# Context-value hi/lo split in cross-attention: share of low parts between GpSimd and VectorE, with the order of the probability residuals

A Trainium2 kernel in raw Bass, reviewed for correctness before it was run.

## The reference

~~~python
import numpy as np
import jax
import jax.numpy as jnp
def _softmax(x, axis=-1):
    return jax.nn.softmax(x, axis=axis)
def _gelu(x):
    return jax.nn.gelu(x, approximate=True)
def _silu(x):
    return jax.nn.silu(x)
def _sigmoid(x):
    return jax.nn.sigmoid(x)
def _layernorm(x, axis=-1, eps=1e-05):
    m = jnp.mean(x, axis=axis, keepdims=True)
    v = jnp.var(x, axis=axis, keepdims=True)
    return (x - m) / jnp.sqrt(v + eps)
def _scatter_add(tgt, idx, src, axis=0):
    return tgt.at[idx].add(src)
def _segment_sum(src, seg, n):
    return jax.ops.segment_sum(src, seg, n)
kernel_name = 'mk_perceiver_d1_seqx_r4_c975f2'
def setup_inputs(seed: int=0):
    np.random.seed(seed)
    _w = jnp.asarray
    def _rec_inputs():
        import jax
        import jax.numpy as jnp
        _rk = jax.random.key(seed)
        x = -0.0003929 + 0.9999 * jax.random.normal(jax.random.fold_in(_rk, 1), (1, 256, 256), jnp.float32)
        _lenS = 256 - jax.random.randint(jax.random.fold_in(_rk, 7), (1,), 0, max(1, 256 // 4) + 1, jnp.int32)
        _lenS2 = 4096 - jax.random.randint(jax.random.fold_in(_rk, 8), (1,), 0, max(1, 4096 // 4) + 1, jnp.int32)
        _ctx_1024P = jax.random.normal(jax.random.fold_in(_rk, 11), (1, 16, 256), jnp.float32)
        _ctx_1024c = jax.random.dirichlet(jax.random.fold_in(_rk, 511), 0.3 * jnp.ones((16,), jnp.float32), (1, 4096))
        _ctx_1024t = jnp.einsum('bsk,bkd->bsd', _ctx_1024c, _ctx_1024P)
        _ctx_1024t = _ctx_1024t * jax.lax.rsqrt(jnp.mean(jnp.square(_ctx_1024t)) + 1e-12) * 0.953939
        ctx_1024 = 2.81802e-05 + 1.00001 * (_ctx_1024t + 0.3 * jax.random.normal(jax.random.fold_in(_rk, 611), (1, 4096, 256), jnp.float32))
        return (x, ctx_1024)
    x, ctx_1024 = _rec_inputs()
    def _L0_xattn_setup():
        import jax, jax.numpy as jnp
        import numpy as np
        B, SQ, SV, D = (8, 512, 512, 256)
        key = jax.random.key(seed)
        kq, kv = jax.random.split(key)
        query = jax.random.normal(kq, (B, SQ, D), dtype=jnp.float32)
        value = jax.random.normal(kv, (B, SV, D), dtype=jnp.float32)
        return {'query': query, 'value': value}
    _L0_xattn_all = _L0_xattn_setup()
    _L0_xattn_in = {k: v for k, v in _L0_xattn_all.items() if k in ()}
    del _L0_xattn_all
    def _L0_attn_setup():
        import math
        import jax, jax.numpy as jnp
        import numpy as np
        N_EMBD = 256
        N_HEAD = 16
        HEAD_DIM = N_EMBD // N_HEAD
        def alibi_slopes(n_heads):
            start = 2.0 ** (-2.0 ** (-(math.log2(n_heads) - 3)))
            return np.array([start * start ** i for i in range(n_heads)], dtype=np.float32)
        key = jax.random.key(seed)
        k1, k2, k3 = jax.random.split(key, 3)
        B, T, C = (2, 512, N_EMBD)
        x = jax.random.normal(k1, (B, T, C), dtype=jnp.float32)
        w_attn = jax.random.normal(k2, (3 * C, C), dtype=jnp.float32) * (1.0 / math.sqrt(C))
        w_proj = jax.random.normal(k3, (C, C), dtype=jnp.float32) * (1.0 / math.sqrt(C))
        return {'x': x, 'w_attn': w_attn, 'w_proj': w_proj}
    _L0_attn_all = _L0_attn_setup()
    _L0_attn_in = {k: v for k, v in _L0_attn_all.items() if k in ('w_attn', 'w_proj')}
    del _L0_attn_all
    def _L0_ffn_setup():
        import jax, jax.numpy as jnp
        import numpy as np
        B, T, C, H, E = (4, 512, 256, 512, 8)
        CAPACITY_FACTOR = 1.0
        key = jax.random.key(seed)
        ks = jax.random.split(key, 5)
        scale = 0.02
        return {'x': jax.random.normal(ks[0], (B, T, C), dtype=jnp.float32), 'Wg': jax.random.normal(ks[1], (E, C), dtype=jnp.float32) * scale, 'W1': jax.random.normal(ks[2], (E, H, C), dtype=jnp.float32) * scale, 'W2': jax.random.normal(ks[3], (E, C, H), dtype=jnp.float32) * scale, 'W3': jax.random.normal(ks[4], (E, H, C), dtype=jnp.float32) * scale}
    _L0_ffn_all = _L0_ffn_setup()
    _L0_ffn_in = {k: v for k, v in _L0_ffn_all.items() if k in ('Wg', 'W1', 'W2', 'W3')}
    del _L0_ffn_all
    return {'x': x, 'ctx_1024': ctx_1024, 'L0_attn_w_attn': _L0_attn_in['w_attn'], 'L0_attn_w_proj': _L0_attn_in['w_proj'], 'L0_ffn_Wg': _L0_ffn_in['Wg'], 'L0_ffn_W1': _L0_ffn_in['W1'], 'L0_ffn_W2': _L0_ffn_in['W2'], 'L0_ffn_W3': _L0_ffn_in['W3']}
def reference(x, ctx_1024, L0_attn_w_attn, L0_attn_w_proj, L0_ffn_Wg, L0_ffn_W1, L0_ffn_W2, L0_ffn_W3):
    import jax
    import jax.numpy as jnp
    def _L0_xattn_ref(query, value):
        import jax, jax.numpy as jnp
        import numpy as np
        B, SQ, SV, D = (8, 512, 512, 256)
        scores = jnp.einsum('bqd,bkd->bqk', query, value)
        distribution = jax.nn.softmax(scores, axis=-1)
        attention = jnp.einsum('bqk,bkd->bqd', distribution, value)
        return attention
    def _L0_attn_ref(x, w_attn, w_proj):
        import math
        import jax, jax.numpy as jnp
        import numpy as np
        N_EMBD = 256
        N_HEAD = 16
        HEAD_DIM = N_EMBD // N_HEAD
        def alibi_slopes(n_heads):
            start = 2.0 ** (-2.0 ** (-(math.log2(n_heads) - 3)))
            return np.array([start * start ** i for i in range(n_heads)], dtype=np.float32)
        B, T, C = x.shape
        H, D = (N_HEAD, HEAD_DIM)
        qkv = x @ w_attn.T
        q, k, v = jnp.split(qkv, 3, axis=-1)
        q = q.reshape(B, T, H, D).transpose(0, 2, 1, 3)
        k = k.reshape(B, T, H, D).transpose(0, 2, 1, 3)
        v = v.reshape(B, T, H, D).transpose(0, 2, 1, 3)
        att = jnp.einsum('bhqd,bhkd->bhqk', q, k) * (1.0 / math.sqrt(D))
        pos = jnp.arange(T)
        rel = pos[None, :] - pos[:, None]
        slopes = jnp.asarray(alibi_slopes(H))[:, None, None]
        causal = rel <= 0
        bias = jnp.where(causal, slopes * rel, -jnp.inf)
        att = att + bias[None]
        att = jax.nn.softmax(att, axis=-1)
        y = jnp.einsum('bhqk,bhkd->bhqd', att, v)
        y = y.transpose(0, 2, 1, 3).reshape(B, T, C)
        return y @ w_proj.T
    def _L0_ffn_ref(x, Wg, W1, W2, W3):
        import jax, jax.numpy as jnp
        import numpy as np
        B, T, C, H, E = (4, 512, 256, 512, 8)
        CAPACITY_FACTOR = 1.0
        b, t, c = x.shape
        e = Wg.shape[0]
        n = b * t
        capacity = max(1, int(CAPACITY_FACTOR * n / e))
        x_flat = x.reshape(n, c)
        scores = (x_flat @ Wg.T).T
        top_vals, token_idx = jax.lax.top_k(scores, capacity)
        token_w = jax.nn.softmax(top_vals, axis=-1)
        xg = x_flat[token_idx]
        h = jax.nn.silu(jnp.einsum('eic,ehc->eih', xg, W1)) * jnp.einsum('eic,ehc->eih', xg, W3)
        y = jnp.einsum('eih,ech->eic', h, W2) * token_w[..., None]
        out = jnp.zeros_like(x_flat).at[token_idx.reshape(-1)].add(y.reshape(-1, c))
        return out.reshape(b, t, c)
    x = x + _L0_xattn_ref(_layernorm(x, axis=-1), ctx_1024)
    x = x + _L0_attn_ref(_layernorm(x, axis=-1), L0_attn_w_attn, L0_attn_w_proj)
    x = x + _L0_ffn_ref(_layernorm(x, axis=-1), L0_ffn_Wg, L0_ffn_W1, L0_ffn_W2, L0_ffn_W3)
    return x
_drawn_inputs = setup_inputs
def setup_inputs(seed=0):
    import zlib
    import numpy as np
    out = dict(_drawn_inputs(seed))
    spreads = {}
    factors = {'L0_ffn_Wg': 8.0, 'L0_ffn_W1': 8.0, 'L0_ffn_W2': 8.0, 'L0_ffn_W3': 8.0}
    for name, (base, spread) in spreads.items():
        noise = np.random.default_rng([zlib.crc32(name.encode()), seed]).standard_normal(out[name].shape)
        drawn = base * np.exp(spread * noise) if base else spread * noise
        out[name] = jnp.asarray(drawn.astype(out[name].dtype))
    for name, factor in factors.items():
        out[name] = (out[name] * factor).astype(out[name].dtype)
    return out
~~~

## The kernel before

This version passed the check below.

Parts that the change does not touch are left out, as marked.

~~~python
import math
from contextlib import ExitStack
import concourse.bass as bass
import concourse.mybir as mybir
FP32 = mybir.dt.float32
FP32R = mybir.dt.float32r
ALU = mybir.AluOpType
ACT = mybir.ActivationFunctionType
AX = mybir.AxisListType
P = 128
T, C, S = 256, 256, 4096
TB, KC = T // P, C // P
CH = 512
NCH = S // CH
NT = CH // P
NH, HD = 16, 16
NG = NH // 4
HPT = P // HD
NO = NH // HPT
E, H, CAP = 8, 512, 32
KH = H // P
EG = E // 4
EPS = 1e-5
MASKED = -1e30
TAKEN = -3e38
SLOPES = [2.0 ** (-0.5 * (h + 1)) for h in range(NH)]
WARM_BEFORE_NORM_0 = 9
WARM_BEFORE_NORM_2 = 8
WARM_PER_ROUND = 4
S_TILES = [(i, b) for i in range(NCH - 3) for b in range(TB)] + [(i, b) for b in range(TB) for i in range(NCH - 3, NCH)]
P_TILES = [(0, 0), (1, 0)] + [t for i in range(2, NCH) for t in ((i, 0), (i - 2, 1))] + [(NCH - 2, 1), (NCH - 1, 1)]
S_AT = {t: n for n, t in enumerate(S_TILES)}
P_AT = {t: n for n, t in enumerate(P_TILES)}
SB, PB, KB = 4, 3, 4
POOL_V_LO = 2
def units(n):
    g, kind = n // 3, n % 3
    return (g, 0, range(0, 4), P) if kind == 0 else (g, 1, range(2 * kind - 2, 2 * kind), 2 * P)
NU = 3 * NG
VECTOR_COPIES = (0, 3, 6, 8, 9)
def build(nc, x, ctx_t, ctx_v, w_qkv, w_proj, w_gate, w_up, w_down, out):
    es = ExitStack()
    with es:
        def sem(name):
            return es.enter_context(nc.semaphore(name))
        cursor = [(nc.sbuf_base + 63) // 64 * 64]
        def at(name, shape, offset, dtype=FP32):
            return nc.alloc_sbuf_tensor_at(name, shape, dtype, offset=offset)
        def region(size):
            first = cursor[0]
            cursor[0] += (size * 4 + 63) // 64 * 64
            return first
        def sb(name, shape, dtype=FP32):
            return at(name, shape, region(math.prod(shape[1:])), dtype)
        x_sb = sb("x_sb", [P, TB, C])
        wqkv_sb = sb("wqkv_sb", [P, KC, 3 * C])
        wproj_sb = sb("wproj_sb", [P, NO, C])
        wg_sb = sb("wg_sb", [P, KC, E])
        ident = sb("ident", [P, P])
        power = sb("power", [P, 1])
        headmask = sb("headmask", [P, HPT])
        slot_no = sb("slot_no", [P, CAP])
        ones_row = sb("ones_row", [E, T])
        stats = sb("stats", [P, TB, 6])
        meanvar = sb("meanvar", [P, TB, 2])
        vareps = sb("vareps", [P, TB])
        rstd = sb("rstd", [P, TB])
        xn = sb("xn", [P, TB, C])
        xnT = sb("xnT", [P, KC, T])
        chunkneg = sb("chunkneg", [P, TB, NCH])
        negmax = sb("negmax", [P, TB])
        rdenom = sb("rdenom", [P, TB])
        q_hi = sb("q_hi", [P, KC, T], FP32R)
        q_lo = sb("q_lo", [P, KC, T], FP32R)
        up_first = region(4 * 2 * KC * H)
        wup_lo = at("wup_lo", [P, 4, 2, KC, H], up_first)
        v_in = at("v_in", [P, NCH, NT, C], up_first)
        v_lo = at("v_lo", [P, NCH, NT, C], up_first, FP32R)
        up_last = region(4 * 2 * KC * H)
        wup_hi = at("wup_hi", [P, 4, 2, KC, H], up_last)
        scores_sb = at("scores_sb", [P, TB, NCH, CH], up_last)
        wup_of = [wup_lo, wup_hi]
        down = region(E * KH * C)
        wdn_sb = at("wdn_sb", [P, E, KH, C], down)
        k_in = at("k_in", [P, KB, KC, CH], down)
        k_lo = at("k_lo", [P, KB, KC, CH], down, FP32R)
        k_hi = at("k_hi", [P, KB, KC, CH], down + KB * KC * CH * 4, FP32R)
        split_probs = region(2 * PB * CH)
        p_hi = at("p_hi", [P, PB, NT, P], split_probs, FP32R)
        p_lo = at("p_lo", [P, PB, NT, P], split_probs + PB * CH * 4, FP32R)
        room = region(NCH * NT * (C + 2))
        v_hi = at("v_hi", [P, NCH, NT, C + 2], room, FP32R)
        over_v_first = room
        over_v = [over_v_first]
        def carve(name, shape, region_at):
            first = region_at[0]
            region_at[0] += (math.prod(shape[1:]) * 4 + 63) // 64 * 64
            return at(name, shape, first)
        kM = carve("kM", [P, NH, T], over_v)
        k_plain = carve("k_plain", [P, 2, T], over_v)
        q_T = carve("q_T", [P, 2, T], over_v)
        aprobs = carve("aprobs", [P, 3, 512], over_v)
        biased = carve("biased", [P, 3, 512], over_v)
        assert over_v[0] <= room + NCH * NT * (C + 2) * 4
        room = region(NH * 3 * P)
        bias = at("bias", [P, NH, 3 * P], room)
        over_bias = [room]
        over_bias_end = cursor[0]
        aprobsT = sb("aprobsT", [P, 2, 4, 3, P])
        y_T = sb("y_T", [P, NO, T])
        UW = 32 * NH // 2
        vpad = sb("vpad", [P, TB, 2 * (UW + HD)])
        v_slots = [vpad[:, b].rearrange("p (u n) -> p u n", u=2)[:, :, 0:UW].rearrange(
            "p u (m d) -> p u m d", d=32)[:, :, :, 0:HD] for b in range(TB)]
        nmax = sb("nmax", [P, NU, 4])
        asum = sb("asum", [P, NO, TB, 4, 2])
        rsum = sb("rsum", [P, NO, TB, HPT])
        rwide = sb("rwide", [P, TB, HPT, HD])
        r_T = at("r_T", [P, NO, T], split_probs + PB * CH * 4)
        over_v = [over_v_first]
        rel = sb("rel", [P, 3 * P])
        scores = carve("scores", [E, T], over_v)
        work = carve("work", [E, T], over_v)
        expd = carve("expd", [E, T], over_v)
        taken = carve("taken", [E, T], over_v)
        place = carve("place", [E, 2, T], over_v)
        top = sb("top", [E, CAP])
        negtop = sb("negtop", [E, 1])
        wsum = sb("wsum", [E, 1])
        pw = sb("pw", [P, TB * E])
        xn_hi, xn_lo = (q[:, :, :].rearrange("p k t -> p (k t)").rearrange("p (b c) -> p b c", b=TB)
                        for q in (q_hi, q_lo))
        onehot = p_hi[:, 0].rearrange("p n q -> p (n q)").rearrange("p (b n) -> p b n", b=TB)
        weighted = carve("weighted", [P, TB, E * CAP], over_bias)
        scatter = carve("scatter", [P, EG, TB, P], over_bias)
        xg_T = carve("xg_T", [P, KC, E * CAP], over_bias)
        act = carve("act", [P, EG, H], over_bias)
        h_T = carve("h_T", [P, EG, KH, P], over_bias)
        y_e = carve("y_e", [P, EG, C], over_bias)
        x_out = carve("x_out", [P, TB, C], over_bias)
        assert over_bias[0] <= over_bias_end
        assert cursor[0] <= 229368, cursor[0]
        banks = [es.enter_context(nc.psum_tensor(f"bank{i}", [P, 512], FP32)) for i in range(8)]
        s_bank, t_bank, o_bank = banks[0:4], [banks[4], banks[5], banks[0]], banks[6:8]
        ln_ps = [banks[2 + b][:, 0:C].rearrange("p (k t) -> p k t", k=KC) for b in range(TB)]
        k_ps, q_ps = ([banks[i][:, 0:C].rearrange("p (m t) -> p m t", m=2) for i in pair] for pair in ((1, 6), (0, 5)))
        v_ps = [banks[i][:, 0:C] for i in (4, 3)]
        as_bank = [banks[0], banks[1], banks[6]]
        at_bank = [banks[7], banks[2]]
        y_ps, r_ps = ([bank[:, at:at + P] for bank in banks[4:6]] for at in (0, P))
        proj_ps = [banks[3][:, 0:C], banks[0][:, 0:C]]
        router_ps = banks[0][0:E, 0:T]
        place_ps = [banks[1][:, 0:TB * E], banks[4][:, 0:TB * E]]
        xg_ps = [banks[3][:, 0:E * CAP], banks[2][:, 0:E * CAP]]
        scatter_ps = banks[0][:, :].rearrange("p (g b t) -> p g b t", g=EG, b=TB)
        up_ps = [[banks[4], banks[5]], [banks[6], banks[7]]]
        hT_ps = [banks[1], banks[0]]
        down_ps = [banks[2][:, 0:C], banks[3][:, 0:C]]
        moe_ps = [banks[4][:, 0:C], banks[5][:, 0:C]]
        x_loaded = sem("x_loaded")
        k_loaded = [sem(f"k_loaded{j}") for j in range(KB)]
        v_loaded = [sem(f"v_loaded{j}") for j in range(NCH)]
        wqkv_loaded = sem("wqkv_loaded")
        wproj_loaded = sem("wproj_loaded")
        wg_loaded = sem("wg_loaded")
# ... lines 166 to 190 left out
        probsT_in_psum = sem("probsT_in_psum")
        p_hi_ready = sem("p_hi_ready")
        p_lo_ready = sem("p_lo_ready")
        values_ready = sem("values_ready")
        qkv_in_psum = sem("qkv_in_psum")
        q_ready = sem("q_ready")
        k_plain_ready = sem("k_plain_ready")
        vpad_ready = sem("vpad_ready")
        rel_step = sem("rel_step")
        rel_ready = sem("rel_ready")
        bias_ready = sem("bias_ready")
        vzero_ready = sem("vzero_ready")
        kM_ready = [sem(f"kM_ready{g}") for g in range(NG)]
        rwide_ready = sem("rwide_ready")
        ascores_ready = sem("ascores_ready")
        biased_ready = sem("biased_ready")
        aprobs_ready = sem("aprobs_ready")
        aprobsT_in_psum = sem("aprobsT_in_psum")
        aprobsT_ready = [sem(f"aprobsT{i}_ready") for i in range(3)]
        y_in_psum = sem("y_in_psum")
        y_T_ready = sem("y_T_ready")
        proj_ready = sem("proj_ready")
        router_in_psum = sem("router_in_psum")
        scores_kept = sem("scores_kept")
        round_ready = sem("round_ready")
        xn_hi_ready = sem("xn_hi_ready")
        xn_lo_ready = sem("xn_lo_ready")
        expd_ready = sem("expd_ready")
        place_ready = sem("place_ready")
        weight_ready = sem("weight_ready")
        wsum_ready = sem("wsum_ready")
        place_in_psum = sem("place_in_psum")
        pw_ready = sem("pw_ready")
        onehot_ready = sem("onehot_ready")
        weighted_ready = sem("weighted_ready")
        xg_in_psum = sem("xg_in_psum")
        xg0_ready = sem("xg0_ready")
        xg1_ready = sem("xg1_ready")
        scatter_in_psum = sem("scatter_in_psum")
        scatter_ready = sem("scatter_ready")
        gate_in_psum = sem("gate_in_psum")
        up_in_psum = sem("up_in_psum")
        silu_ready = sem("silu_ready")
        act_ready = sem("act_ready")
        hT_in_psum = sem("hT_in_psum")
        hT_ready = sem("hT_ready")
        down_in_psum = sem("down_in_psum")
        y_e_ready = sem("y_e_ready")
        moe_in_psum = sem("moe_in_psum")
        x_final = sem("x_final")
        def transposed(n):
            g, b, heads, keys = units(n)
            to = aprobsT[:, g % 2, heads[0]:heads[-1] + 1]
            if b == 0:
                return to[:, :, 0], at_bank[n % 2][:, :].rearrange("p (h q) -> p h q", h=4)
            return to[:, :, 1:3], at_bank[n % 2][:, :].rearrange("p (h m q) -> p h m q", h=2, m=2)
        block = es.enter_context(nc.Block())
        @block.sync
        def _(sync):
            sync.dma_start(x_sb[:, :, :], x).then_inc(x_loaded, 16)
            for i in range(KB):
                sync.dma_start(k_in[:, i], ctx_t[i]).then_inc(k_loaded[i], 16)
            for i in range(KB, NCH):
                sync.wait_ge(scores_in_psum, S_AT[i - KB, 1] + 1)
                sync.dma_start(k_in[:, i % KB], ctx_t[i]).then_inc(k_loaded[i % KB], 16)
                sync.dma_start(v_in[:, i - KB], ctx_v[i - KB]).then_inc(v_loaded[i - KB], 16)
            for i in range(NCH - KB, NCH):
                sync.dma_start(v_in[:, i], ctx_v[i]).then_inc(v_loaded[i], 16)
            sync.dma_start(wqkv_sb[:, :, :], w_qkv).then_inc(wqkv_loaded, 16)
            sync.dma_start(wproj_sb[:, :, :], w_proj).then_inc(wproj_loaded, 16)
            sync.dma_start(wg_sb[:, :, :], w_gate).then_inc(wg_loaded, 16)
            sync.wait_ge(scores_in_psum, TB * NCH)
            for g in range(EG):
                sync.dma_start(wdn_sb[:, 4 * g:4 * g + 4], w_down[:, 4 * g:4 * g + 4]).then_inc(wdn_loaded[g], 16)
            sync.wait_ge(probsT_in_psum, TB * NCH)
            sync.dma_start(wup_hi[:, :, :, :, :], w_up[:, 4:8]).then_inc(wup_loaded[1], 16)
            sync.wait_ge(values_ready, TB * NCH)
            sync.dma_start(wup_lo[:, :, :, :, :], w_up[:, 0:4]).then_inc(wup_loaded[0], 16)
            for b in range(TB):
                sync.wait_ge(x_final, b + 1)
                sync.dma_start(out[:, b], x_out[:, b]).then_inc(out_stored, 16)
            sync.wait_ge(out_stored, 16 * TB)
        @block.gpsimd
        def _(pool):
            nc.gpsimd.memset(ident[:, :], 0.0).then_inc(const_step, 1)
            nc.gpsimd.memset(power[:, :], -0.5).then_inc(power_ready, 1)
            pool.wait_ge(const_step, 1)
            nc.gpsimd.affine_select(out=ident[:, :], in_=ident[:, :], compare_op=ALU.not_equal, fill=1.0, base=0,
                                    pattern=[[-1, P]], channel_multiplier=1).then_inc(ident_ready, 1)
            def rstd_of(n, b):
                pool.wait_ge(vareps_ready, TB * n + b + 1)
                nc.gpsimd.tensor_tensor(rstd[:, b:b + 1], vareps[:, b:b + 1], power[:, :],
                                        ALU.pow).then_inc(rstd_ready, 1)
            pool.wait_ge(power_ready, 1)
            for b in range(TB):
                rstd_of(0, b)
            nc.gpsimd.iota(rel[:, 0:2 * P], pattern=[[1, 2 * P]], base=-P, channel_multiplier=-1,
                           allow_small_or_imprecise_dtypes=True).then_inc(rel_step, 1)
            nc.gpsimd.iota(rel[:, 2 * P:], pattern=[[1, P]], base=0, channel_multiplier=-1,
                           allow_small_or_imprecise_dtypes=True).then_inc(rel_step, 1)
            pool.wait_ge(rel_step, 2)
            nc.gpsimd.affine_select(out=rel[:, 0:2 * P], in_=rel[:, 0:2 * P], compare_op=ALU.is_ge, fill=MASKED,
                                    base=P, pattern=[[-1, 2 * P]], channel_multiplier=1).then_inc(rel_ready, 1)
            nc.gpsimd.affine_select(out=rel[:, 2 * P:], in_=rel[:, 2 * P:], compare_op=ALU.is_ge, fill=MASKED,
                                    base=0, pattern=[[-1, P]], channel_multiplier=1).then_inc(rel_ready, 1)
            nc.gpsimd.memset(headmask[:, :], 1.0).then_inc(const_step, 1)
            nc.gpsimd.memset(ones_row[:, :], 1.0).then_inc(consts_ready, 1)
            nc.gpsimd.iota(slot_no[:, :], pattern=[[1, CAP]], base=1, channel_multiplier=0,
                           allow_small_or_imprecise_dtypes=True).then_inc(consts_ready, 1)
            pool.wait_ge(const_step, 2)
            nc.gpsimd.affine_select(out=headmask[:, :], in_=headmask[:, :], compare_op=ALU.is_ge, fill=0.0, base=0,
                                    pattern=[[-HD, HPT]], channel_multiplier=1).then_inc(const_step, 1)
            pool.wait_ge(const_step, 3)
            nc.gpsimd.affine_select(out=headmask[:, :], in_=headmask[:, :], compare_op=ALU.is_ge, fill=0.0,
                                    base=HD - 1, pattern=[[HD, HPT]],
                                    channel_multiplier=-1).then_inc(consts_ready, 1)
            nc.gpsimd.memset(vpad[:, :, :], 0.0).then_inc(vzero_ready, 1)
            nc.gpsimd.memset(v_hi[:, :, :, C:C + 1].bitcast(FP32), 1.0).then_inc(v_ones_ready, 1)
            nc.gpsimd.memset(v_hi[:, :, :, C + 1:C + 2].bitcast(FP32), 0.0).then_inc(v_ones_ready, 1)
            def bias_heads(first, end):
                for h in range(first, end):
                    nc.gpsimd.tensor_scalar(bias[:, h], rel[:, :], SLOPES[h], None, ALU.mult).then_inc(bias_ready, 1)
            def split_v_hi(i):
                pool.wait_ge(v_loaded[i], 16)
                nc.gpsimd.tensor_copy(v_hi[:, i, :, 0:C], v_in[:, i]).then_inc(v_hi_ready, 1)
            def split_v_lo(i):
                pool.wait_ge(v_hi_ready, i + 1)
                nc.gpsimd.tensor_tensor(v_lo[:, i], v_in[:, i], v_hi[:, i, :, 0:C].bitcast(FP32),
                                        ALU.subtract).then_inc(v_lo_ready, 1)
            pool.wait_ge(rel_ready, 2)
            bias_heads(0, 2)
            for i in range(POOL_V_LO):
                split_v_hi(i)
                split_v_lo(i)
            for i in range(POOL_V_LO, NCH):
                split_v_hi(i)
                bias_heads(2 * i - 2, 2 * i)
            bias_heads(2 * NCH - 2, NH)
            for b in range(TB):
                rstd_of(1, b)
            pool.wait_ge(consts_ready, 3)
            for g in (1, 3):
                for b in range(TB):
                    pool.wait_ge(k_plain_ready, b + 1)
                    cols = slice(b * P, (b + 1) * P)
                    for h in range(4 * g, 4 * g + 4):
                        nc.gpsimd.tensor_scalar(kM[:, h, cols], k_plain[:, h // HPT, cols],
                                                headmask[:, h % HPT:h % HPT + 1], None,
                                                ALU.mult).then_inc(kM_ready[g], 1)
            for b in range(TB):
                rstd_of(2, b)
            pool.wait_ge(xn_hi_ready, 1)
            nc.gpsimd.tensor_tensor(xn_lo, xn[:, :, :], xn_hi.bitcast(FP32), ALU.subtract).then_inc(xn_lo_ready, 1)
            pool.wait_ge(onehot_ready, TB)
            pool.wait_ge(pw_ready, 1)
            nc.gpsimd.tensor_tensor(weighted[:, :, :].rearrange("p b (e j) -> p (b e) j", j=CAP),
                                    onehot.rearrange("p b (e j) -> p (b e) j", j=CAP).bitcast(FP32),
                                    pw[:, :].unsqueeze(2).to_broadcast([P, TB * E, CAP]),
                                    ALU.mult).then_inc(weighted_ready, 1)
        @block.vector
        def _(dve):
            steps = [0]
            def step(ins):
                steps[0] += 1
                ins.then_inc(dve_step, 1)
                dve.wait_ge(dve_step, steps[0])
            def norm_stats(b):
                step(nc.vector.bn_stats(stats[:, b], x_sb[:, b]))
                step(nc.vector.bn_aggr(meanvar[:, b], stats[:, b]))
                nc.vector.tensor_scalar(vareps[:, b:b + 1], meanvar[:, b, 1:2], EPS, None,
                                        ALU.add).then_inc(vareps_ready, 1)
            def norm_apply(n, b):
                dve.wait_ge(rstd_ready, TB * n + b + 1)
                nc.vector.tensor_scalar(xn[:, b], x_sb[:, b], meanvar[:, b, 0:1], rstd[:, b:b + 1], ALU.subtract,
                                        ALU.mult).then_inc(xn_ready, 1)
            dve.wait_ge(x_loaded, 16)
            for b in range(TB):
                norm_stats(b)
            for b in range(TB):
                norm_apply(0, b)
            dve.wait_ge(k_hi_ready, 1)
            for k in range(KC):
                nc.vector.tensor_tensor(k_lo[:, 0, k], k_in[:, 0, k], k_hi[:, 0, k].bitcast(FP32),
                                        ALU.subtract).then_inc(k_lo_ready, 1)
                b = k
                dve.wait_ge(q_hi_ready, b + 1)
                cols = slice(b * P, (b + 1) * P)
                nc.vector.tensor_tensor(q_lo[:, :, cols], ln_ps[b], q_hi[:, :, cols].bitcast(FP32),
                                        ALU.subtract).then_inc(q_lo_ready, 1)
            def split_k_lo(i):
                dve.wait_ge(k_hi_ready, i + 1)
                nc.vector.tensor_tensor(k_lo[:, i % KB], k_in[:, i % KB], k_hi[:, i % KB].bitcast(FP32),
                                        ALU.subtract).then_inc(k_lo_ready, 2)
            def split_v_lo(i):
                dve.wait_ge(v_lo_ready, i)
                dve.wait_ge(v_hi_ready, i + 1)
                nc.vector.tensor_tensor(v_lo[:, i], v_in[:, i], v_hi[:, i, :, 0:C].bitcast(FP32),
                                        ALU.subtract).then_inc(v_lo_ready, 1)
            def chunk_max(i, b):
                n = S_AT[i, b]
                dve.wait_ge(scores_kept_s, n + 1)
                nc.vector.tensor_reduce(chunkneg[:, b, i:i + 1], scores_sb[:, b, i], AX.X, ALU.max,
                                        negate=True).then_inc(chunkmax_ready, 1)
            def row_max(b):
                dve.wait_ge(chunkmax_ready, S_AT[NCH - 1, b] + 1)
                nc.vector.tensor_reduce(negmax[:, b:b + 1], chunkneg[:, b], AX.X, ALU.min).then_inc(negmax_ready, 1)
            def lo_of(i, b):
                h = P_AT[i, b]
                dve.wait_ge(p_hi_ready, h + 1)
                nc.vector.tensor_tensor(p_lo[:, h % PB].rearrange("p n q -> p (n q)"), t_bank[h % PB][:, :],
                                        p_hi[:, h % PB].rearrange("p n q -> p (n q)").bitcast(FP32),
                                        ALU.subtract).then_inc(p_lo_ready, 1)
            def add_attention(b):
                dve.wait_ge(values_ready, P_AT[NCH - 1, b] + 1)
                step(nc.vector.reciprocal(rdenom[:, b:b + 1], o_bank[b][:, C:C + 1]))
                step(nc.vector.scalar_tensor_tensor(x_sb[:, b], o_bank[b][:, 0:C], rdenom[:, b:b + 1], x_sb[:, b],
                                                    ALU.mult, ALU.add))
            for i in range(NCH - 3):
                split_k_lo(i + 1)
                for b in range(TB):
                    chunk_max(i, b)
            for i in range(NCH - 3, NCH):
                if i < NCH - 1:
                    split_k_lo(i + 1)
                chunk_max(i, 0)
            row_max(0)
            chunk_max(NCH - 3, 1)
            lo_of(*P_TILES[0])
            chunk_max(NCH - 2, 1)
            chunk_max(NCH - 1, 1)
            row_max(1)
            lo_of(*P_TILES[1])
            for i in range(2, NCH):
                split_v_lo(i)
                for h in (2 * i - 2, 2 * i - 1):
                    lo_of(*P_TILES[h])
            lo_of(*P_TILES[TB * NCH - 2])
            add_attention(0)
            norm_stats(0)
            lo_of(*P_TILES[TB * NCH - 1])
            norm_apply(1, 0)
            add_attention(1)
            norm_stats(1)
            norm_apply(1, 1)
            dve.wait_ge(consts_ready, 3)
            def mask_k(g, b):
                dve.wait_ge(k_plain_ready, b + 1)
                cols = slice(b * P, (b + 1) * P)
                for h in range(4 * g, 4 * g + 4):
                    nc.vector.tensor_scalar(kM[:, h, cols], k_plain[:, h // HPT, cols],
                                            headmask[:, h % HPT:h % HPT + 1], None, ALU.mult).then_inc(kM_ready[g], 1)
            def bias_unit(n):
                g, b, heads, keys = units(n)
                dve.wait_ge(ascores_ready, n + 1)
                dve.wait_ge(bias_ready, 4 * (g + 1))
                if n >= 3:
                    dve.wait_ge(aprobs_ready, n - 2)
                for m, j in enumerate(heads):
                    at = (1 - b) * 2 * P
                    last = nc.vector.tensor_tensor_reduce(
                        out=biased[:, n % 3, m * keys:(m + 1) * keys], in0=as_bank[n % 3][:, m * keys:(m + 1) * keys],
                        in1=bias[:, 4 * g + j, at:at + keys], scale=-1.0, scalar=-MASKED, op0=ALU.add, op1=ALU.min,
                        accum_out=nmax[:, n, m:m + 1])
                last.then_inc(biased_ready, 1)
            def copy_transposed(n):
                dve.wait_ge(aprobsT_in_psum, n + 1)
                if n >= 6:
                    dve.wait_ge(y_in_psum, TB * (n // 3 - 2) + (1 if n % 3 == 0 else 2))
                nc.vector.tensor_copy(*transposed(n)).then_inc(aprobsT_ready[n % 3], 1)
            def spread_sums(o, b):
                dve.wait_ge(aprobs_ready, 6 * o + (4, 6)[b])
                step(nc.vector.reciprocal(rsum[:, o, b], asum[:, o, b].rearrange("p j u -> p (j u)")))
                if o:
                    dve.wait_ge(y_in_psum, TB * (2 * o - 1) + b + 1)
                nc.vector.tensor_copy(rwide[:, b], rsum[:, o, b].unsqueeze(2).to_broadcast(
                    [P, HPT, HD])).then_inc(rwide_ready, 1)
            def normalize_y(o, b):
                cols = slice(b * P, (b + 1) * P)
                dve.wait_ge(y_in_psum, TB * (2 * o + 1) + b + 1)
                step(nc.vector.tensor_copy(r_T[:, o, cols], r_ps[b]))
                nc.vector.tensor_tensor(y_T[:, o, cols], y_ps[b], r_T[:, o, cols], ALU.mult).then_inc(y_T_ready, 1)
            def add_projected(b):
                dve.wait_ge(proj_ready, b + 1)
                step(nc.vector.tensor_tensor(x_sb[:, b], proj_ps[b], x_sb[:, b], ALU.add))
                norm_stats(b)
            mask_k(0, 0)
            mask_k(0, 1)
            for n in range(NU):
                bias_unit(n)
                if n == 3:
                    for b in range(TB):
                        mask_k(2, b)
                if n - 2 in VECTOR_COPIES:
                    copy_transposed(n - 2)
                if n > 0 and n % 6 == 0:
                    for b in range(TB):
                        spread_sums(n // 6 - 1, b)
                if n > 6 and n % 6 == 2:
                    for b in range(TB):
                        normalize_y(n // 6 - 1, b)
            for b in range(TB):
                spread_sums(NO - 1, b)
            for b in range(TB):
                normalize_y(NO - 1, b)
            add_projected(0)
            add_projected(1)
            norm_apply(2, 0)
            norm_apply(2, 1)
            dve.wait_ge(router_in_psum, 1)
            for r in range(CAP // 8):
                best = top[:, 8 * r:8 * r + 8]
                left = router_ps if r == 0 else work[:, :]
                step(nc.vector.max(best, left))
                if r == 0:
                    nc.vector.tensor_scalar(negtop[:, :], top[:, 0:1], -1.0, None, ALU.mult)
                nc.vector.match_replace(out=work[:, :], in_to_replace=best, in_values=left,
                                        imm_value=TAKEN).then_inc(round_ready, 1)
                dve.wait_ge(round_ready, r + 1)
                if r == 0:
                    nc.vector.tensor_copy(scores[:, :], router_ps).then_inc(scores_kept, 1)
            step(nc.vector.tensor_scalar(taken[:, :], work[:, :], TAKEN / 2, None, ALU.is_le))
            step(nc.vector.tensor_tensor_scan(place[:, 0], ones_row[:, :], taken[:, :], 0.0, ALU.mult, ALU.add))
            nc.vector.tensor_tensor(place[:, 0], place[:, 0], taken[:, :], ALU.mult).then_inc(place_ready, 1)
            dve.wait_ge(expd_ready, 1)
            nc.vector.tensor_tensor_reduce(out=expd[:, :], in0=expd[:, :], in1=taken[:, :], scale=1.0, scalar=0.0,
                                           op0=ALU.mult, op1=ALU.add, accum_out=wsum[:, :]).then_inc(wsum_ready, 1)
            dve.wait_ge(place_in_psum, 1)
            for b in range(TB):
                nc.vector.tensor_tensor(onehot[:, b].rearrange("p (e j) -> p e j", j=CAP),
                                        place_ps[0][:, b * E:(b + 1) * E].unsqueeze(2).to_broadcast([P, E, CAP]),
                                        slot_no[:, :].unsqueeze(1).to_broadcast([P, E, CAP]),
                                        ALU.is_equal).then_inc(onehot_ready, 1)
            dve.wait_ge(wsum_ready, 1)
            step(nc.vector.reciprocal(wsum[:, :], wsum[:, :]))
            nc.vector.tensor_scalar(place[:, 1], expd[:, :], wsum[:, :], None, ALU.mult).then_inc(weight_ready, 1)
            dve.wait_ge(place_in_psum, 2)
            nc.vector.tensor_copy(pw[:, :], place_ps[1]).then_inc(pw_ready, 1)
            dve.wait_ge(xg_in_psum, 2)
            nc.vector.tensor_copy(xg_T[:, 1], xg_ps[1]).then_inc(xg1_ready, 1)
            for g in range(EG):
                dve.wait_ge(silu_ready, g + 1)
                dve.wait_ge(up_in_psum, g + 1)
                nc.vector.tensor_tensor(act[:, g], up_ps[g][1][:, :], act[:, g], ALU.mult).then_inc(act_ready, 1)
            for g in range(EG):
                dve.wait_ge(down_in_psum, g + 1)
                nc.vector.tensor_copy(y_e[:, g], down_ps[g]).then_inc(y_e_ready, 1)
            for b in range(TB):
                dve.wait_ge(moe_in_psum, b + 1)
                nc.vector.tensor_tensor(x_out[:, b], moe_ps[b], x_sb[:, b], ALU.add).then_inc(x_final, 1)
        @block.scalar
        def _(scalar):
            def norm_T(n, b):
                scalar.wait_ge(xnT_in_psum, TB * n + b + 1)
                nc.scalar.activation(xnT[:, :, b * P:(b + 1) * P], ln_ps[b], ACT.Copy).then_inc(xnT_ready, 1)
            def split_k_hi(i):
                scalar.wait_ge(k_loaded[i % KB], 16 * (i // KB + 1))
                nc.scalar.activation(k_hi[:, i % KB], k_in[:, i % KB], ACT.Copy).then_inc(k_hi_ready, 1)
            def keep_scores(i, b):
                n = S_AT[i, b]
                scalar.wait_ge(scores_in_psum, n + 1)
                nc.scalar.activation(scores_sb[:, b, i], s_bank[n % SB][:, :], ACT.Copy).then_inc(scores_kept_s, 1)
            def exps(i, b):
                scalar.wait_ge(negmax_ready, b + 1)
                scalar.wait_ge(scores_kept_s, S_AT[i, b] + 1)
                nc.scalar.activation(scores_sb[:, b, i], scores_sb[:, b, i], ACT.Exp,
                                     bias=negmax[:, b:b + 1]).then_inc(probs_ready, 1)
            def hi_of(i, b):
# ... lines 558 to 573 left out
            keep_scores(NCH - 1, 0)
            exps(*P_TILES[0])
            keep_scores(NCH - 3, 1)
            exps(*P_TILES[1])
            hi_of(*P_TILES[0])
            keep_scores(NCH - 2, 1)
            keep_scores(NCH - 1, 1)
            hi_of(*P_TILES[1])
            exps(*P_TILES[2])
            exps(*P_TILES[3])
            for h in range(2, TB * NCH):
                hi_of(*P_TILES[h])
                if h + 2 < TB * NCH:
                    exps(*P_TILES[h + 2])
            norm_T(1, 0)
            def copy_v(b):
# ... lines 590 to 649 left out
        def _(pe):
# ... lines 651 to 701 left out
            for i, b in S_TILES[:-1]:
                scores_of(i, b)
            transpose_of(*P_TILES[0])
            scores_of(*S_TILES[-1])
            transpose_of(*P_TILES[1])
            pe.wait_ge(v_ones_ready, 2)
            for h in range(TB * NCH):
                values_of(*P_TILES[h])
                if h == 0:
                    pe.wait_ge(scores_kept_s, S_AT[NCH - 1, 0] + 1)
                if h < 2:
                    transpose_of(*P_TILES[h + 2])
                if h == 2:
                    transpose_of(*P_TILES[4])
                if 2 <= h and h + 3 < TB * NCH:
                    transpose_of(*P_TILES[h + 3])
                if h == TB * NCH - 2:
                    norm_T(1, 0)
# ... lines 720 to 883 left out
def kernel(x, ctx_1024, L0_attn_w_attn, L0_attn_w_proj, L0_ffn_Wg, L0_ffn_W1, L0_ffn_W2, L0_ffn_W3):
# ... lines 885 to 907 left out
    aps = [nc.dram_tensor(k, a.shape, mybir.dt.from_np(a.dtype), kind="ExternalInput").ap()
           for k, a in arrays.items()]
    aps.append(nc.dram_tensor("x_out_dram", (P, TB, C), FP32, kind="ExternalOutput").ap())
# ... lines 911 to 914 left out
~~~

## The change

The cross-attention carries each context value as a rounded high part and a low residual. The change has GpSimd compute the low part of three chunks instead of two, taking one large subtraction off VectorE where the values matmuls begin. GpSimd builds four bias heads up front so that its later interleaving of bias work is unchanged. VectorE computes the probability residual of tile 2 straight after tile 1, and each remaining value split is placed one tile earlier relative to the residuals.

~~~diff
--- before.py
+++ after.py
@@ -31,9 +31,9 @@
 P_TILES = [(0, 0), (1, 0)] + [t for i in range(2, NCH) for t in ((i, 0), (i - 2, 1))] + [(NCH - 2, 1), (NCH - 1, 1)]
 S_AT = {t: n for n, t in enumerate(S_TILES)}
 P_AT = {t: n for n, t in enumerate(P_TILES)}
 SB, PB, KB = 4, 3, 4
-POOL_V_LO = 2
+POOL_V_LO = 3
 def units(n):
     g, kind = n // 3, n % 3
     return (g, 0, range(0, 4), P) if kind == 0 else (g, 1, range(2 * kind - 2, 2 * kind), 2 * P)
 NU = 3 * NG
@@ -317,9 +317,9 @@
                 pool.wait_ge(v_hi_ready, i + 1)
                 nc.gpsimd.tensor_tensor(v_lo[:, i], v_in[:, i], v_hi[:, i, :, 0:C].bitcast(FP32),
                                         ALU.subtract).then_inc(v_lo_ready, 1)
             pool.wait_ge(rel_ready, 2)
-            bias_heads(0, 2)
+            bias_heads(0, 2 * POOL_V_LO - 2)
             for i in range(POOL_V_LO):
                 split_v_hi(i)
                 split_v_lo(i)
             for i in range(POOL_V_LO, NCH):
@@ -419,12 +419,14 @@
             chunk_max(NCH - 2, 1)
             chunk_max(NCH - 1, 1)
             row_max(1)
             lo_of(*P_TILES[1])
-            for i in range(2, NCH):
+            lo_of(*P_TILES[2])
+            for i in range(POOL_V_LO, NCH):
                 split_v_lo(i)
-                for h in (2 * i - 2, 2 * i - 1):
+                for h in (2 * i - 3, 2 * i - 2):
                     lo_of(*P_TILES[h])
+            lo_of(*P_TILES[TB * NCH - 3])
             lo_of(*P_TILES[TB * NCH - 2])
             add_attention(0)
             norm_stats(0)
             lo_of(*P_TILES[TB * NCH - 1])
~~~

## The check

The check is the build for the chip, then a run in the instruction-level simulator with its race detector on. The run must end, and the outputs must be finite and agree with the reference within bounds. The ways it can end:

A. it passes
B. a data race: two accesses to the same memory (SBUF, PSUM or DRAM) that nothing orders, a PSUM bank conflict among them
C. a semaphore race: a wait that different increments can meet, or an increment or clear that is not ordered with a wait and can change what the wait sees
D. deadlock or hang: instructions wait on each other for ever, whether the build finds the cycle, the simulator stops, or the run times out
E. NaN or inf turns up in an output or on the way
F. wrong values: finite, but they differ from the reference by more than the check allows
G. a read of memory that was never written or still holds another tile's data, or an access out of bounds
H. the build refuses the kernel: no space, an operand or instruction that the hardware rules do not allow, or a check of the builder such as low-precision accumulation
I. the chip stops the program with an error

## The review, before the run

**Coverage of the value splits.** `NCH` is 8. GpSimd now does high and low for chunks 0, 1 and 2, then high only for 3 to 7. VectorE's `for i in range(POOL_V_LO, NCH)` does low for 3 to 7. Each chunk gets one low part. The residual is written in place over `v_in`, which shares its address with `v_lo`, as before.

**Bias heads.** `bias_heads(0, 2 * POOL_V_LO - 2)` gives heads 0 to 3. The loop from i = 3 gives (4,6), (6,8), (8,10), (10,12), (12,14), and the tail gives 14 and 15. That is sixteen heads in order, so `bias_ready` ends at 16 and `dve.wait_ge(bias_ready, 4 * (g + 1))` keeps its meaning.

**`v_lo_ready`, with two incrementing engines.** GpSimd raises it to 1, 2 and 3. VectorE's first split has i = 3 and runs `dve.wait_ge(v_lo_ready, i)`, so it cannot increment before GpSimd's third. Later waits for 4 to 7 are met by VectorE's own earlier increments. Value i + 1 therefore always means that chunks 0 to i are done, and no wait can be met by the wrong increment.

**GpSimd reading its own output.** The Trainium skill, in "GPSIMD Engine Reference", says consecutive Pool instructions need a semaphore when one core reads what another core wrote. Here `pool.wait_ge(v_hi_ready, i + 1)` stands before the subtraction, and chunk 2 uses the same helper. VectorE's split of chunk 3 waits for `v_hi_ready` at 4.

**Coverage and order of residuals.** VectorE runs tiles 0, 1, 2, then (3,4), (5,6), (7,8), (9,10), (11,12), then 13, 14 and 15. This is every tile once and in rising order, so `p_lo_ready` count h + 1 still means tile h. The tail before `add_attention(0)` is still tile 14.

**Deadlock.** In `P_TILES`, chunk i from 2 onward first appears at h = 2i − 2: chunk 3 at tile 4, chunk 7 at tile 12. VectorE splits chunk i before residual 2i − 3, so the low part precedes its first consumer.

Residual 2 needs transpose 2, which follows `values_of` for tile 0 on TensorE. That needs residual 0 and GpSimd's chunk 0. Transpose 4 follows values tile 2, which needs residual 2 and GpSimd's chunk 2, and neither waits on a later VectorE instruction.

The earlier splits depend only on `v_loaded` and GpSimd. Loads 0 to 3 wait on score tiles that finish before the values phase, and loads 4 to 7 follow. GpSimd waits on nothing from VectorE until `rstd_of(1, b)`, after all splits. There is no cycle.

**Reuse of `p_lo` and of the transpose banks.** `PB` is 3. `transpose_of(*P_TILES[h + 3])` follows values tile h in TensorE order; tiles 2 and 3 follow values 0 and 1. Residual h waits on `p_hi_ready`, hence on that transpose, so the slot's earlier reader is done. Bank 0, used by tile 2, is guarded by the wait on `scores_kept_s` before transpose 2. None of this relied on the removed VectorE split.

**Later reuse.** The `wup_lo` load waits for `values_ready` at 16, after every read of `v_lo`. `v_hi`, `bias` and the k buffers keep their writers.

**Numerics and legality.** The chunk-2 subtraction uses the form, dtypes and shape GpSimd already used for chunks 0 and 1. No allocation changes.

**Least trusted place.** The body of `values_of` is not shown. If it skipped the `v_lo_ready` wait for chunk 2 and relied on `p_lo_ready`, chunk 2 would now be unordered, since GpSimd rather than VectorE writes it. Chunks 0 and 1 already came from GpSimd and needed a direct wait, so a uniform wait on i + 1 is the likely form.

Chances: A 92%, B 3%, C 1%, D 2%, E 0.3%, F 1%, G 0.3%, H 0.3%, I 0.1%.

Forecast: A

## The result

The version passed the check. It also gave the right result on a Trainium2 chip.

## An earlier try

An earlier version of this change read memory that it had not written, or went out of bounds:

~~~text
RuntimeError: Attempt to read data for sbuf tensor bias_86 (id: 43) accessed memory that's uninitialized
~~~

From that version to this one:

~~~diff
--- before.py
+++ after.py
@@ -312,19 +312,19 @@
                     nc.gpsimd.tensor_scalar(bias[:, h], rel[:, :], SLOPES[h], None, ALU.mult).then_inc(bias_ready, 1)
             def split_v_hi(i):
                 pool.wait_ge(v_loaded[i], 16)
                 nc.gpsimd.tensor_copy(v_hi[:, i, :, 0:C], v_in[:, i]).then_inc(v_hi_ready, 1)
             def split_v_lo(i):
                 pool.wait_ge(v_hi_ready, i + 1)
                 nc.gpsimd.tensor_tensor(v_lo[:, i], v_in[:, i], v_hi[:, i, :, 0:C].bitcast(FP32),
                                         ALU.subtract).then_inc(v_lo_ready, 1)
             pool.wait_ge(rel_ready, 2)
-            bias_heads(0, 2)
+            bias_heads(0, 2 * POOL_V_LO - 2)
             for i in range(POOL_V_LO):
                 split_v_hi(i)
                 split_v_lo(i)
             for i in range(POOL_V_LO, NCH):
                 split_v_hi(i)
                 bias_heads(2 * i - 2, 2 * i)
             bias_heads(2 * NCH - 2, NH)
             for b in range(TB):
                 rstd_of(1, b)
~~~

## Which parts matter

Each of these was run through the same check:

- the change without its part at lines 35 to 35 (from `POOL_V_LO = 2`) of the kernel before: failed with a data race ("RaceCondition: Single-core race (core 0) / WRITE(p_lo_79) without proper synchronization with prior op READ(p_lo_79) which is PE instruction #136, but this WRITE is only synchronized with PE instructions through #133. / Prior Instruction I-1064 :  PE Matmult out=[dt.float32@bank6_set:[[512, 128], [1, 258]]] in=[dt.float32r@v_hi_80_set+1032:[[8256, 128], [1, 258]], dt.float32r@p_lo_79_set+512:[[1536, 128], [1, 128]]] start_tensor_calc=False stop_tensor_calc=False tile_size=(128, 128) tile_position=(0, 0) ")
- the change without its part at lines 321 to 321 (from `bias_heads(0, 2)`) of the kernel before: read memory that it had not written, or went out of bounds ("RuntimeError: Attempt to read data for sbuf tensor bias_86 (id: 43) accessed memory that's uninitialized")
- the change without its part at lines 423 to 427 (from `for i in range(2, NCH):`) of the kernel before: failed with a data race ("RaceCondition: Single-core race (core 0) / READ(v_in_70) without proper synchronization with prior op WRITE(v_lo_71) which is Pool instruction #32, but this READ is only synchronized with Pool instructions through #31. / Prior Instruction I-199 :  PL TensorTensor wait:S[v_hi_ready]>=3 out=[dt.float32r@v_lo_71_set+2048:[[8192, 128], [1, 1024]]] in=[dt.float32@v_in_70_set+2048:[[8192, 128], [1, 1024]], dt.float32@v_hi_80_set+2064:[[8256, 128], [258, 4], [1, 256]]] op=AluOpType.subtract  update:S[v_lo_ready]++1")

## Why

The change moves one chunk's residual from VectorE to GpSimd. It holds because three places that depend on that boundary move together. The runs with a part left out, and the earlier try, show each one failing alone.

**One writer for each value residual.** GpSimd runs `split_v_lo` for chunks 0, 1 and 2, and `for i in range(POOL_V_LO, NCH):` on VectorE starts at 3. With the VectorE hunk left out, the loop still begins at 2, so both engines split chunk 2. VectorE's wait for `v_lo_ready` of 2 is met by GpSimd's chunks 0 and 1 and says nothing about its third. The race report names `READ(v_in_70)` against `WRITE(v_lo_71)` at offset 2048. A chunk is NT × C = 1024 elements, so that is chunk 2, and `v_lo` shares its address with `v_in`.

**One count fed by two engines.** `dve.wait_ge(v_lo_ready, i)` makes VectorE's first increment, at i = 3, come after GpSimd's three. A value of i + 1 therefore means that chunks 0 to i are done. Dropping that wait was not run.

**Every residual tile once.** VectorE now takes tiles 0, 1 and 2, then tiles 2i − 3 and 2i − 2 for i from 3 to 7, then 13, 14 and 15. With `POOL_V_LO` left at 2, the loop begins at i = 2 and computes tiles 1 and 2 again. The second write of tile 1 repeats a wait for `p_hi_ready` of 2 that is already met, so nothing in it waits for the matmul that reads the slot. The report shows this: a write of `p_lo_79` against a TensorE read at offset 512, which is slot 1, paired with `v_hi` at offset 1032, which is 4 × 258 and so chunk 1. `P_TILES[1]` is (1, 0).

In the passing order, tile h uses slot h % 3. Its transpose stands after values tile h − 3 in TensorE order, and `lo_of` waits on `p_hi_ready`, so the old reader has finished.

**Sixteen bias heads.** The loop over chunks emits heads 2i − 2 and 2i − 1, and now starts at i = 3, which is head 4. `bias_heads(0, 2 * POOL_V_LO - 2)` fills heads 0 to 3 first. The earlier try kept `bias_heads(0, 2)`, so heads 2 and 3 were never written. Unit 0 waits for `bias_ready` of 4, which heads 0, 1, 4 and 5 satisfied, and then reads heads 0 to 3. The tool reported an uninitialised read of `bias_86`. Only 14 increments were left in total, so the last group's wait for 16 could not have been met either. The run stopped before that.

**What stays open.** Nothing shown tells whether VectorE gained time. No run started both engines' splits from the boundary at 3 with a different residual order (the run without the VectorE hunk kept the old order but also split chunk 2 twice), so moving each split one tile earlier is not shown to be needed for correctness. The body of `values_of` is left out; the pass under the race detector is the evidence that TensorE waits for chunk 2 correctly.

## On a chip

This version also gave the right result on a Trainium2 chip, so the main question a simulator pass leaves has an answer. A right result in one run does not measure timing margins. The order on GpSimd rests on the code's `pool.wait_ge(v_hi_ready, i + 1)`, which fits the Trainium skill's "GPSIMD Engine Reference": consecutive Pool instructions are no barrier between cores, and the page asks for a wait on the producer's completion semaphore where one core reads what another wrote.

## The review in hindsight

The forecast was right. It was decided by counting three sequences end to end: chunks per engine, bias heads 0 to 15, and residual tiles 0 to 15. Each of those counts is what one of the left-out parts breaks. The step on `v_lo_ready`, that VectorE "cannot increment before GpSimd's third", also kept the shared count sound.

One sentence is loose: "GpSimd waits on nothing from VectorE until `rstd_of(1, b)`, after all splits." `rstd_of(0, b)` waits on `vareps_ready`, which VectorE increments, and it stands before the splits. It does no harm, because VectorE's first `norm_stats` calls wait only on `x_loaded` and its own steps.

The doubt about `values_of` was fair while that body was left out, and the pass under the race detector answers it.

## What to carry to other kernels

When a constant moves work from one engine to another, list every loop start and every fixed number derived from the old boundary, then count each sequence from first to last for gaps and repeats. A gap can slip past a counting semaphore: fourteen bias heads still satisfied a wait for four while two needed heads were unwritten. A repeat can slip past too: a wait already met the first time does not protect a buffer written a second time. Where two engines raise one semaphore and a partial count has to stand for definite work, check that the increments come in one order: on `v_lo_ready` here, the second engine's first increment waits for all of the first engine's.
